# Retiming of the side-task plan: second cross-attention, its layer norms, and the late expert-weight preparation

A Trainium2 kernel in raw Bass, reviewed for correctness before it was run.

## The reference

~~~python
import numpy as np
import jax
import jax.numpy as jnp
def _softmax(x, axis=-1):
    return jax.nn.softmax(x, axis=axis)
def _gelu(x):
    return jax.nn.gelu(x, approximate=True)
def _silu(x):
    return jax.nn.silu(x)
def _sigmoid(x):
    return jax.nn.sigmoid(x)
def _layernorm(x, axis=-1, eps=1e-05):
    m = jnp.mean(x, axis=axis, keepdims=True)
    v = jnp.var(x, axis=axis, keepdims=True)
    return (x - m) / jnp.sqrt(v + eps)
def _scatter_add(tgt, idx, src, axis=0):
    return tgt.at[idx].add(src)
def _segment_sum(src, seg, n):
    return jax.ops.segment_sum(src, seg, n)
kernel_name = 'mk_flamingo_gated_d2_seqx_r4_57d6a2'
def setup_inputs(seed: int=0):
    np.random.seed(seed)
    _w = jnp.asarray
    def _rec_inputs():
        import jax
        import jax.numpy as jnp
        _rk = jax.random.key(seed)
        x = -0.000125 + 0.9999 * jax.random.normal(jax.random.fold_in(_rk, 1), (8, 512, 512), jnp.float32)
        _lenS = 512 - jax.random.randint(jax.random.fold_in(_rk, 7), (8,), 0, max(1, 512 // 4) + 1, jnp.int32)
        _lenS2 = 64 - jax.random.randint(jax.random.fold_in(_rk, 8), (8,), 0, max(1, 64 // 4) + 1, jnp.int32)
        _ctx_2048P = jax.random.normal(jax.random.fold_in(_rk, 11), (8, 16, 512), jnp.float32)
        _ctx_2048c = jax.random.dirichlet(jax.random.fold_in(_rk, 511), 0.3 * jnp.ones((16,), jnp.float32), (8, 64))
        _ctx_2048t = jnp.einsum('bsk,bkd->bsd', _ctx_2048c, _ctx_2048P)
        _ctx_2048t = _ctx_2048t * jax.lax.rsqrt(jnp.mean(jnp.square(_ctx_2048t)) + 1e-12) * 0.953939
        ctx_2048 = -1.52775e-05 + 0.999936 * (_ctx_2048t + 0.3 * jax.random.normal(jax.random.fold_in(_rk, 611), (8, 64, 512), jnp.float32))
        _validS = jnp.arange(512)[None, :] < _lenS[:, None]
        _validS2 = jnp.arange(64)[None, :] < _lenS2[:, None]
        _causal = jnp.tril(jnp.ones((512, 512), dtype=bool))
        mask_BxS2_bk0 = jnp.logical_not(jnp.broadcast_to(_validS2[:, :], (8, 64)))
        _g = jax.random.normal(jax.random.fold_in(_rk, 9001), (2, 2), jnp.float32)
        _g = jnp.sign(_g) * jnp.maximum(jnp.abs(_g), 1.0) + (_g == 0) * 1.0
        g_xattn = _g[0]
        g_ffn = _g[1]
        return (x, ctx_2048, mask_BxS2_bk0, g_xattn, g_ffn)
    x, ctx_2048, mask_BxS2_bk0, g_xattn, g_ffn = _rec_inputs()
    def _L0_xattn_setup():
        import jax, jax.numpy as jnp
        import numpy as np
        EPS = 1e-06
        NUM_HEADS = 16
        def _feature_map(x):
            return jnp.where(x > 0, x + 1.0, jnp.exp(x))
        key = jax.random.key(seed)
        ks = jax.random.split(key, 7)
        B, L, S, D = (4, 1024, 1024, 512)
        sc = 1.0 / np.sqrt(D)
        return {'query': jax.random.normal(ks[0], (B, L, D), jnp.float32), 'kv': jax.random.normal(ks[1], (B, S, D), jnp.float32), 'Wq': jax.random.normal(ks[2], (D, D), jnp.float32) * sc, 'Wg': jax.random.normal(ks[3], (D, D), jnp.float32) * sc, 'bg': jnp.ones((D,), jnp.float32), 'Wkv': jax.random.normal(ks[4], (2 * D, D), jnp.float32) * sc, 'Wo': jax.random.normal(ks[5], (D, D), jnp.float32) * sc}
    _L0_xattn_all = _L0_xattn_setup()
    _L0_xattn_in = {k: v for k, v in _L0_xattn_all.items() if k in ('Wq', 'Wg', 'bg', 'Wkv', 'Wo')}
    del _L0_xattn_all
    def _L0_ffn_setup():
        import jax, jax.numpy as jnp
        import numpy as np
        L, N, E, H, K = (512, 8, 512, 2048, 8)
        key = jax.random.key(seed)
        ks = jax.random.split(key, 6)
        return {'x': jax.random.normal(ks[0], (L, N, E), dtype=jnp.float32), 'proj1': jax.random.normal(ks[1], (H, E), dtype=jnp.float32) * 0.02, 'proj1_bias': jax.random.normal(ks[2], (H,), dtype=jnp.float32) * 0.02, 'proj2': jax.random.normal(ks[3], (E, H), dtype=jnp.float32) * 0.02, 'proj2_bias': jax.random.normal(ks[4], (E,), dtype=jnp.float32) * 0.02, 'gate_w': jax.random.normal(ks[5], (E, K), dtype=jnp.float32)}
    _L0_ffn_all = _L0_ffn_setup()
    _L0_ffn_in = {k: v for k, v in _L0_ffn_all.items() if k in ('proj1', 'proj1_bias', 'proj2', 'proj2_bias', 'gate_w')}
    del _L0_ffn_all
    def _L1_xattn_setup():
        import jax, jax.numpy as jnp
        import numpy as np
        key = jax.random.key(seed)
        k1, k2, k3 = jax.random.split(key, 3)
        B, S, D, M = (8, 512, 512, 128)
        hidden_states = jax.random.normal(k1, (B, S, D), dtype=jnp.float32)
        memory_tokens = jax.random.normal(k2, (B, M, D), dtype=jnp.float32)
        memory_mask = jax.random.randint(k3, (B, M), 0, 2).astype(jnp.bool_)
        return {'hidden_states': hidden_states, 'memory_tokens': memory_tokens, 'memory_mask': memory_mask}
    _L1_xattn_all = _L1_xattn_setup()
    _L1_xattn_in = {k: v for k, v in _L1_xattn_all.items() if k in ()}
    del _L1_xattn_all
    def _L1_ffn_setup():
        import jax, jax.numpy as jnp
        import numpy as np
        TOP_K = 8
        NUM_GROUPS = 8
        key = jax.random.key(seed)
        ks = jax.random.split(key, 6)
        T_B, T_S, H, I, E, G = (1, 512, 512, 192, 32, NUM_GROUPS)
        hidden_states = jax.random.normal(ks[0], (T_B, T_S, H), dtype=jnp.float32)
        gate_weight = jax.random.normal(ks[1], (E, H), dtype=jnp.float32) * 0.02
        gate_up_proj = jax.random.normal(ks[2], (E, 2 * I, H), dtype=jnp.float32) * 0.02
        down_proj = jax.random.normal(ks[3], (E, H, I), dtype=jnp.float32) * 0.02
        merge_groups = jax.random.randint(ks[4], (E,), 0, G, dtype=jnp.int64)
        merge_groups = merge_groups.at[:G].set(jnp.arange(G, dtype=jnp.int64))
        dominant_experts = jax.random.randint(ks[5], (G,), 0, E, dtype=jnp.int64)
        return {'hidden_states': hidden_states, 'gate_weight': gate_weight, 'gate_up_proj': gate_up_proj, 'down_proj': down_proj, 'merge_groups': merge_groups, 'dominant_experts': dominant_experts}
    _L1_ffn_all = _L1_ffn_setup()
    _L1_ffn_in = {k: v for k, v in _L1_ffn_all.items() if k in ('gate_weight', 'gate_up_proj', 'down_proj', 'merge_groups', 'dominant_experts')}
    del _L1_ffn_all
    return {'x': x, 'ctx_2048': ctx_2048, 'mask_BxS2_bk0': mask_BxS2_bk0, 'g_xattn': g_xattn, 'g_ffn': g_ffn, 'L0_xattn_Wq': _L0_xattn_in['Wq'], 'L0_xattn_Wg': _L0_xattn_in['Wg'], 'L0_xattn_bg': _L0_xattn_in['bg'], 'L0_xattn_Wkv': _L0_xattn_in['Wkv'], 'L0_xattn_Wo': _L0_xattn_in['Wo'], 'L0_ffn_proj1': _L0_ffn_in['proj1'], 'L0_ffn_proj1_bias': _L0_ffn_in['proj1_bias'], 'L0_ffn_proj2': _L0_ffn_in['proj2'], 'L0_ffn_proj2_bias': _L0_ffn_in['proj2_bias'], 'L0_ffn_gate_w': _L0_ffn_in['gate_w'], 'L1_ffn_gate_weight': _L1_ffn_in['gate_weight'], 'L1_ffn_gate_up_proj': _L1_ffn_in['gate_up_proj'], 'L1_ffn_down_proj': _L1_ffn_in['down_proj'], 'L1_ffn_merge_groups': _L1_ffn_in['merge_groups'], 'L1_ffn_dominant_experts': _L1_ffn_in['dominant_experts']}
def reference(x, ctx_2048, mask_BxS2_bk0, g_xattn, g_ffn, L0_xattn_Wq, L0_xattn_Wg, L0_xattn_bg, L0_xattn_Wkv, L0_xattn_Wo, L0_ffn_proj1, L0_ffn_proj1_bias, L0_ffn_proj2, L0_ffn_proj2_bias, L0_ffn_gate_w, L1_ffn_gate_weight, L1_ffn_gate_up_proj, L1_ffn_down_proj, L1_ffn_merge_groups, L1_ffn_dominant_experts):
    import jax
    import jax.numpy as jnp
    def _L0_xattn_ref(query, kv, Wq, Wg, bg, Wkv, Wo):
        import jax, jax.numpy as jnp
        import numpy as np
        EPS = 1e-06
        NUM_HEADS = 16
        def _feature_map(x):
            return jnp.where(x > 0, x + 1.0, jnp.exp(x))
        B, L, D = query.shape
        S = kv.shape[1]
        H = NUM_HEADS
        hd = D // H
        q = query @ Wq.T
        gate = jax.nn.sigmoid(query @ Wg.T + bg)
        kvp = kv @ Wkv.T
        k, v = jnp.split(kvp, 2, axis=-1)
        q = _feature_map(q.reshape(B, L, H, hd).transpose(0, 2, 1, 3))
        k = _feature_map(k.reshape(B, S, H, hd).transpose(0, 2, 1, 3))
        v = v.reshape(B, S, H, hd).transpose(0, 2, 1, 3)
        kv_summary = jnp.einsum('bhsd,bhse->bhde', k, v)
        k_sum = k.sum(axis=-2)
        z = 1.0 / (jnp.einsum('bhld,bhd->bhl', q, k_sum)[..., None] + EPS)
        attn = jnp.einsum('bhld,bhde->bhle', q, kv_summary) * z
        attn = attn.transpose(0, 2, 1, 3).reshape(B, L, D)
        out = attn * gate @ Wo.T
        return out
    def _L0_ffn_ref(x, proj1, proj1_bias, proj2, proj2_bias, gate_w):
        import jax, jax.numpy as jnp
        import numpy as np
        L, N, E, H, K = (512, 8, 512, 2048, 8)
        dst = jnp.argmax(jnp.einsum('lne,ek->lnk', x, gate_w), axis=-1)
        h = jax.nn.gelu(jnp.einsum('lne,he->lnh', x, proj1) + proj1_bias, approximate=False)
        out = jnp.einsum('lnh,eh->lne', h, proj2) + proj2_bias
        del dst
        return out
    def _L1_xattn_ref(hidden_states, memory_tokens, memory_mask):
        import jax, jax.numpy as jnp
        import numpy as np
        B, S, D = hidden_states.shape
        scale = 1.0 / jnp.sqrt(jnp.asarray(D, hidden_states.dtype))
        scores = jnp.einsum('bsd,bmd->bsm', hidden_states, memory_tokens) * scale
        neg_inf = jnp.asarray(-1e+30, scores.dtype)
        scores = jnp.where(memory_mask[:, None, :], scores, neg_inf)
        attn = jax.nn.softmax(scores, axis=-1)
        readout = jnp.einsum('bsm,bmd->bsd', attn, memory_tokens)
        valid_b = jnp.any(memory_mask, axis=-1)
        out = jnp.where(valid_b[:, None, None], readout, jnp.zeros_like(readout))
        return out
    def _L1_ffn_ref(hidden_states, gate_weight, gate_up_proj, down_proj, merge_groups, dominant_experts):
        import jax, jax.numpy as jnp
        import numpy as np
        TOP_K = 8
        NUM_GROUPS = 8
        B, S, H = hidden_states.shape
        G = dominant_experts.shape[0]
        x = hidden_states.reshape(-1, H)
        logits = jnp.einsum('th,eh->te', x, gate_weight)
        probs = jax.nn.softmax(logits.astype(jnp.float32), axis=-1).astype(logits.dtype)
        top_val, top_idx = jax.lax.top_k(probs, TOP_K)
        top_val = top_val / jnp.sum(top_val, axis=-1, keepdims=True)
        sel_group = merge_groups[top_idx]
        onehot = jax.nn.one_hot(sel_group, G, dtype=top_val.dtype)
        w_tg = jnp.einsum('tk,tkg->tg', top_val, onehot)
        gu = gate_up_proj[dominant_experts]
        dn = down_proj[dominant_experts]
        h = jnp.einsum('th,goh->tgo', x, gu)
        gate, up = jnp.split(h, 2, axis=-1)
        act = jax.nn.silu(gate) * up
        y = jnp.einsum('tgi,ghi->tgh', act, dn)
        out = jnp.einsum('tg,tgh->th', w_tg, y)
        return out.reshape(B, S, H)
    x = x + jnp.tanh(g_xattn[0]) * _L0_xattn_ref(_layernorm(x, axis=-1), ctx_2048, L0_xattn_Wq, L0_xattn_Wg, L0_xattn_bg, L0_xattn_Wkv, L0_xattn_Wo)
    x = x + jnp.tanh(g_ffn[0]) * _L0_ffn_ref(_layernorm(x, axis=-1), L0_ffn_proj1, L0_ffn_proj1_bias, L0_ffn_proj2, L0_ffn_proj2_bias, L0_ffn_gate_w)
    x = x + jnp.tanh(g_xattn[1]) * _L1_xattn_ref(_layernorm(x, axis=-1), ctx_2048, mask_BxS2_bk0)
    x = x + jnp.tanh(g_ffn[1]) * _L1_ffn_ref(_layernorm(x, axis=-1), L1_ffn_gate_weight, L1_ffn_gate_up_proj, L1_ffn_down_proj, L1_ffn_merge_groups, L1_ffn_dominant_experts)
    return x
_drawn_inputs = setup_inputs
def setup_inputs(seed=0):
    import zlib
    import numpy as np
    out = dict(_drawn_inputs(seed))
    spreads = {'g_ffn': (-1.0, 0.6), 'L0_xattn_bg': (1.0, 0.6)}
    factors = {'L0_xattn_Wq': 7.965,
     'L0_ffn_proj1_bias': 8.0,
     'L0_ffn_proj2_bias': 4.607,
     'L1_ffn_gate_weight': 8.0,
     'L1_ffn_gate_up_proj': 5.568,
     'L1_ffn_down_proj': 5.603}
    for name, (base, spread) in spreads.items():
        noise = np.random.default_rng([zlib.crc32(name.encode()), seed]).standard_normal(out[name].shape)
        drawn = base * np.exp(spread * noise) if base else spread * noise
        out[name] = jnp.asarray(drawn.astype(out[name].dtype))
    for name, factor in factors.items():
        out[name] = (out[name] * factor).astype(out[name].dtype)
    return out
~~~

## The kernel before

This version passed the check below.

Parts that the change does not touch are left out, as marked.

~~~python
import concourse.bass as bass
import concourse.mybir as mybir
F32 = mybir.dt.float32
F16 = mybir.dt.float16
I32 = mybir.dt.int32
U32 = mybir.dt.uint32
U8 = mybir.dt.uint8
ALU = mybir.AluOpType
ACT = mybir.ActivationFunctionType
AX = mybir.AxisListType
P = 128
NB, TOK, D = 8, 512, 512
NT = TOK // P
NC = D // P
CTX = 64
HD = 32
HPT = P // HD
HID = 2048
NH = HID // P
NE, NG, INTER = 32, 8, 192
GR = NG * INTER
NR = GR // P
Y_SCALE = 512.0
W_TOP = 2.0 ** 14
F_TOP = 2.0 ** 12
A_TOP = 2.0 ** 15
P_SCALE = 2.0 ** 14
EXP_BITS = 0x7F800000
TINY = 2.0 ** -100
NORM2 = 516.0
NW = P + HPT
PASSES = ((0, 0), (0, 1), (1, 0))
NPASS = 3 * NC
F_A11, F_A12, F_A22, F_S2, F_S3, F_S4, F_S1 = range(7)
T_1, T_4, T_3, T_2 = range(4)
HT = TOK // 2
NQ = NR // 2
Q_EARLY = 5
SIZE = {"q": NC, "g": NC, "o": NC, "1": NH, "2": NH, "gate": NR, "up": NR, "d": NR, "s": 4 * NQ, "gw": 1}
GROUPS = ([("both", n, t) for n in "qgo" for t in range(NC)]
          + [(how, n, t) for n in ("1", "2") for how in ("max", "col") for t in range(SIZE[n])]
          + [("max", n, t) for n in ("gate", "up", "d") for t in range(NR)]
          + [("col", "s", t) for t in range(4 * Q_EARLY)]
          + [("both", "gw", 0)])
N_D = len(GROUPS)
GROUPS += ([("col", "d", t) for t in range(4)] + [("col", "s", t) for t in range(4 * Q_EARLY, 4 * NQ)]
           + [("col", "d", t) for t in range(4, NR)])
W_OF = {(n, t): w for w, (how, n, t) in enumerate(GROUPS) if how != "max"}
COL0 = {"q": 0, "g": 4, "o": 8, "1": 12, "2": 40, "gate": 0, "up": 12, "d": 24, "gw": 36}
BOUNDED = ("1", "gate", "up")
N_O = 12
N_B = N_O + 4 * NH
def place(w):
    if w >= N_D:
        return 8 + w - N_D
    return w if w < 2 * NC else w % 4
def signal(w):
    return (w - N_D) % 8 if w >= N_D else place(w)
def before_in_place(w):
    return w - (2 * NC if w < 3 * NC else 4)
class Once:
    def __init__(self, eng):
        self.eng, self.seen = eng, {}
    def wait_ge(self, sem, v):
        if v > self.seen.get(sem.name, 0):
            self.eng.wait_ge(sem, v)
            self.seen[sem.name] = v
class Plan:
    def __init__(self, ring):
        self.steps, self.nth, self.count = [], {}, {}
        self.ring, self.turn = ring, 0
        self.bank, self.former, self.latest = {}, {}, {}
    def add(self, kind, *key, banks=0, at=None):
        step = (kind, *key)
        assert step not in self.nth, step
        self.count[kind] = self.count.get(kind, 0) + 1
        self.nth[step] = self.count[kind]
        self.steps.append(step)
        for i in range(banks):
            b = self.ring[self.turn % len(self.ring)]
            self.turn += 1
            self.use(step, i, b)
        if at is not None:
            self.use(step, 0, at)
    def use(self, step, i, b):
        self.bank[step, i] = b
        self.former[step, i] = self.latest.get(b)
        self.latest[b] = (step, i)
def in_blocks(i):
    ph, b = i
    return ph == "F" and b > 0
def make_plan():
    P_ = Plan(list(range(8)))
    add = P_.add
    load, pre, post = [0], [0], [0]
    late, scaled, formed = [], set(), set()
    def flush():
        due = late[:]
        late.clear()
        for f in due:
            f()
    def weight_loads():
        while load[0] < N_D and (load[0] < 2 * NC or post[0] > max(before_in_place(load[0]), load[0] - 4 * NC)):
            was = before_in_place(load[0])
            if was >= 0 and GROUPS[was][1] == "s" and was not in formed:
                break
            add("wload", load[0])
            load[0] += 1
    def weights(upto=N_D):
        flush()
        if post[0] >= upto:
            return
        if pre[0] < min(upto, load[0]):
            weight_loads()
            how, name, t = GROUPS[pre[0]]
            if how != "col":
                add("wmax", pre[0])
                if t == SIZE[name] - 1:
                    add("all", name)
                    late.append(lambda: after_max(name))
            pre[0] += 1
        if post[0] < pre[0]:
            w = post[0]
            how, name, t = GROUPS[w]
            if how == "max":
                post[0] += 1
            elif name == "s":
                if "gate" in scaled and "up" in scaled:
                    forms(w)
                    post[0] += 1
            elif name in scaled:
                add("wsplit", w)
                late.append(lambda: add("wlo", w))
                post[0] += 1
        weight_loads()
    def after(k, f):
        late.append(f if k == 0 else lambda: after(k - 1, f))
    def forms(w):
        add("fsplit", w)
        late.append(lambda: add("flo", w))
        if GROUPS[w][2] % 2:
            after(1, lambda: add("fhi", w))
            def done():
                add("flo2", w)
                formed.update((w - 1, w))
            after(2, done)
    def after_max(name):
        add("pow", name)
        scaled.add(name)
        if name in BOUNDED:
            add("bound", name)
        if name in ("2", "d"):
            add("half", name)
            after(6, lambda: add("hscale", name))
    def weights_until(n):
        while post[0] < n:
            weights(n)
        while late:
            flush()
    def block_tasks(i):
        def stats(ts):
            for t in ts:
                add("stat", i, t)
            if NT - 1 in ts:
                add("rs", i)
        def tile(t):
            add("norm", i, t)
            add("block", i, t)
            add("bstore", i, t)
            if t == NT - 1:
                add("bload", i)
        def whole(cs):
            for c in cs:
                add("whole", i, c)
        return ([lambda: stats((0, 1)), lambda: stats((2, 3))] + [lambda t=t: tile(t) for t in range(NT)]
                + [None] * 3 + [lambda: whole((0, 1)), lambda: whole((2, 3)), None])
    def ln_tasks(i, apart=False):
        if in_blocks(i):
            return block_tasks(i)
        if i[0] in "LM":
            return second_tasks(i)
        def stat(t):
            add("stat", i, t)
            if t == NT - 1:
                add("rs", i)
        def step(t):
            if t > 1:
                add("turn", i, t - 2, banks=1)
            if t < NT:
                add("norm", i, t)
        whole = [lambda: [stat(t) for t in range(NT)]]
        return ([lambda t=t: stat(t) for t in range(NT)] if apart else whole) + [lambda t=t: step(t) for t in range(NT + 2)]
    def second_tasks(i):
        ph, b = i
        gap, wide = [None] if b > 0 else [], [None] * (2 * (b == 0))
        def stats(ts):
            def go():
                for t in ts:
                    add("stat", i, t)
                if NT - 1 in ts:
                    add("rs", i)
            return go
        def norm(t):
            return lambda: add("norm", i, t)
        def turn(t, nxt=None):
            def go():
                add("turn" if ph == "L" else "mturn", i, t, banks=1)
                if nxt is not None:
                    add("norm", i, nxt)
            return go
        begin = [stats((0, 1)), stats((2, 3)), None]
        if ph == "L":
            return begin + [norm(0), norm(1), None, turn(0, 2), *gap, turn(1, 3), *gap, turn(2), *gap, turn(3), None]
        def sums(p):
            return [lambda: add("tsum", b, p), lambda: add("tsum2", b, p), lambda: add("thi", b, p), lambda: add("tlo", b, p)]
        def both(f, g):
            def go():
                f()
                g()
            return go
        s0, s1 = sums(0), sums(1)
        def step(kind):
            return lambda: add(kind, b)
        return begin + [norm(0), norm(2), None, turn(0, 1), *gap, turn(2, 3), None, *s0, turn(1), *gap, turn(3), None, None, *wide,
                        both(lambda: add("router", b, banks=1), s1[0]), both(step("rexp"), s1[1]),
                        both(step("rout2"), s1[2]), both(step("rout3"), s1[3]), step("rout4"), step("rout5")]
    add("kvload")
    add("xload0")
    add("vload")
    weight_loads()
    norms = ln_tasks(("A", 0), apart=True)
    def norm(k=1):
        for _ in range(k):
            norms.pop(0)()
    def seen(k=1):
        for _ in range(k):
            how, name, t = GROUPS[pre[0]]
            add("wmax", pre[0])
            pre[0] += 1
            if t == NC - 1:
                add("all", name)
    def split(name):
        for _ in range(NC):
            add("wsplit", post[0])
            late.append(lambda w=post[0]: add("wlo", w))
            post[0] += 1
        weight_loads()
    for t in range(4):
        add("kvk", t, banks=1)
    norm(4)
    for t in range(4):
        add("kmin", t)
        if t < 2:
            norm()
        else:
            seen()
        add("kphi", t)
        if t > 1:
            seen()
    add("kvv", 0, banks=1)
    norm(2)
    add("kvv", 1, banks=1)
    add("pow", "q")
    split("q")
    add("keysv", 0)
    norm(2)
    flush()
    add("ctxmax")
    add("all", "c")
    add("kvv", 2, banks=1)
    seen(2)
    add("keysv", 1)
    seen(2)
    add("kvv", 3, banks=1)
    add("keysv", 2)
    add("pow", "g")
    split("g")
    add("small")
    add("xload", "A", 1)
    for j in range(NC):
        add("q", 0, j, banks=1)
        flush()
        if j == 0:
            add("keysv", 3)
        else:
            seen()
    scaled.update("qg")
    add("consts")
    add("xload", "A", 2)
    norms = ln_tasks(("A", 1), apart=True)
    for j in range(NC):
        add("gate", 0, j, banks=1)
        norm()
    add("vmax")
    add("all", "v")
    add("all", "b1")
    seen()
    for t in range(4):
        add("kvsum", t, banks=4)
        norm()
    add("pow", "v")
    for t in range(NT):
        if t < 2:
            norm()
        add("numden", 0, t, banks=2)
    add("pow", "o")
    scaled.add("o")
    owed = [0.0]
    rate = [(N_B - post[0] + 6) / (7 * 12.0), N_B]
    def some():
        flush()
        owed[0] += rate[0]
        while owed[0] >= 1:
            weights(rate[1])
            owed[0] -= 1
    for b in range(1, NB):
        norms = ln_tasks(("A", b + 1) if b + 1 < NB else ("F", 0), apart=True)
        for j in range(NC):
            add("q", b, j, banks=1)
            add("att", b - 1, j, banks=1)
            if j > 0:
                add("attlo", b - 1, j - 1)
            if b == 1:
                weights(N_O)
            else:
                some()
        for j in range(NC):
            add("gate", b, j, banks=1)
            if b == 2 and j == 3:
                add("tables")
                late.append(lambda: add("pow", "c"))
            if j == 0:
                add("attlo", b - 1, NT - 1)
            if b == NB - 1 and j > 0:
                add("numden", b, j - 1, banks=2)
            for _ in range(2 if j < 2 else 1):
                norms.pop(0)()
            some()
        if b == 1:
            weights_until(N_O)
            add("oscale")
        for t in range(NT):
            norms.pop(0)()
            add("out", b - 1, t, banks=1)
            if b < NB - 1:
                add("numden", b, t, banks=2)
            else:
                if t == 0:
                    add("numden", b, NT - 1, banks=2)
                add("att", b, t, banks=1)
                if t > 0:
                    add("attlo", b, t - 1)
            some()
        add("xstore", "A", b - 1)
        if b + 2 < NB:
            add("xload", "A", b + 2)
        else:
            add("xload", "F", b + 2 - NB)
    add("attlo", NB - 1, NT - 1)
    for t in range(NT):
        add("out", NB - 1, t, banks=1)
        some()
    add("xstore", "A", NB - 1)
    add("b2")
    weights_until(N_B)
    P_.ring, P_.turn = [4, 5, 6, 7], 0
    add("bias", 0)
    total = NB * NH
    owed[0] = 0.0
    rate[:] = [(N_D - post[0] + 6) / ((NB - 1) * 2.0 * NH - 12 * (NB - 1) - 8), N_D]
    side = []
    def beside():
        flush()
        f = side.pop(0) if side else None
        if f:
            f()
        else:
            some()
    def first_tasks(b):
        def split():
            add("cxsplit", b)
            if b + 1 < NB:
                add("cxload", b + 1)
        return [*ln_tasks(("L", b))[:2], split]
    def attention_tasks(b):
        L, M = ln_tasks(("L", b)), ln_tasks(("M", b))
        def both(f, g):
            def go():
                f()
                g()
            return go
        def read(t):
            return lambda: add("read", b, t, banks=1)
        def step(kind):
            return lambda: add(kind, b)
        def gsum():
            add("gsum", b, banks=1)
            if b == 0:
                add("gload", 0)
                add("gload", 1)
        ahead = [None] * (5 if b < 2 else 0)
        one, more, wide = [None], [None] * (b > 1), [None] * (2 * (b == 0))
        first = first_tasks(b) if b != 1 else []
        return [*ahead, *first, *L[3:], lambda: add("scores", b, banks=1), None, step("sexp"), step("soft2"),
                step("soft3"), None, *wide, *[None] * (b == 1), lambda: add("pturn", b, banks=1), None, None, read(0), read(1), read(2), *more, read(3), *M,
                *more, *wide, *one, lambda: add("rturn", b, banks=1), *one, gsum]
    for J in range(total + 2):
        if J < total:
            b, j = divmod(J, NH)
            add("up", b, j, banks=1)
            if J == total - 1:
                for t in range(4):
                    add("wload", W_OF["d", t])
            beside()
            if side and J >= total - NH:
                beside()
        if J >= 2:
            bd, jd = divmod(J - 2, NH)
            add("down", bd, jd)
            if jd == NH - 1:
                for t in range(NT):
                    add("res2", bd, t)
                if bd == NB - 1:
                    while side:
                        f = side.pop(0)
                        if f:
                            f()
                add("xstore", "F", bd)
                if 0 < bd < NB - 2:
                    add("xload", "F", bd + 2)
                elif bd == NB - 2:
                    add("xload", "E", 0)
            elif J < total:
                if jd == 1 and bd + 1 < NB:
                    if bd == 0:
                        add("xload", "F", 2)
                    side += ln_tasks(("F", bd + 1)) + [lambda b=bd + 1: add("bias", b)]
                elif jd == 1:
                    weights_until(N_D)
                    add("cxload", 0)
                    side += attention_tasks(0) + first_tasks(1)
                elif bd == NB - 1 and jd == 8:
                    add("xload", "E", 1)
            beside()
            for _ in range(2):
                if side and J >= total - NH:
                    beside()
    while side:
        f = side.pop(0)
        if f:
            f()
    P_.ring, P_.turn = [7], 0
    total = NB * NR
    finer = []
    def finish_weights():
        at_slot = {}
        def put(k, kind, w):
            at_slot.setdefault(k, []).append((kind, w))
        for t in range(NR):
            k = (0, 3, 11, 17, 27, 30, 34, 38, 41, 44, 47, 50)[t]
            put(k, "wsplit", W_OF["d", t])
            put(k + 1, "wlo", W_OF["d", t])
            if t >= 4:
                put((11, 19)[t // 4 - 1], "wload", W_OF["d", t])
        s0 = W_OF["s", 4 * Q_EARLY]
        for i in range(4):
            put(0 if i < 2 else 5, "wload", s0 + i)
        for i, k in ((0, 19), (2, 25)):
            put(k, "fsplit", s0 + i)
            put(k + 1, "flo", s0 + i)
            put(k + 1, "fsplit", s0 + i + 1)
            put(k + 2, "flo", s0 + i + 1)
            put(k + 5, "fhi", s0 + i + 1)
            put(k + 6, "flo2", s0 + i + 1)
        def portion(k):
            def go():
                for kind, w in at_slot.get(k, []):
                    add(kind, w)
            return go
        return [portion(k) for k in range(max(at_slot) + 1)] + [lambda: add("xload", "E", 2)]
    def apart():
        f = side.pop(0) if side else None
        if f:
            f()
        f = finer.pop(0) if finer else None
        if f:
            f()
        group_load()
    due = []
    def group_load():
        if due and ("gsum", due[0] // NR) in P_.nth:
            add("gload", due.pop(0))
    def down(d, ts):
        if not 0 <= d < total:
            return
        bd, jd = divmod(d, NR)
        add("dn", d, ts)
        if jd == NR - 1:
            for t in ts:
                add("res3", bd, t)
            if ts[-1] == NT - 1 and bd < NB - 1:
                add("xstore", "E", bd)
    for s in range(total + 3):
        b, j = divmod(s, NR)
        if s < total:
            if j == 0 and b == 0:
                finer = finish_weights()
            if j == 0 and b + 1 < NB:
                assert not side
                side = attention_tasks(b + 1)
        if 1 <= s <= total:
            add("mix", s - 1)
            if s + 1 < total:
                due.append(s + 1)
                group_load()
        if s < total:
            add("p16", s, at=4)
        apart()
        down(s - 3, (0,))
        apart()
        if s < total:
            add("p45", s, at=5)
        down(s - 3, (1,))
        apart()
        if 1 <= s <= total:
            add("mhi", s - 1)
        if s < total:
            add("p7", s, at=4)
        down(s - 3, (2,))
        apart()
        if s < total:
            add("p23", s, at=6)
            if j == 5 and 0 < b < NB - 2:
                add("xload", "E", b + 2)
        down(s - 3, (3,))
        apart()
    return P_
def build(nc, x_in, ctx_in, ctx_t, mask_in, gx_in, gf_in, wq, wg, bg, wkv, wo, w1, b1, w2, b2,
          gw, gup, dnp, mg, dom, xa, xb, yscr, gscr, out, stack):
    plan = make_plan()
    nth, bank_of = plan.nth, plan.bank
    KB = 256
    arena = stack.enter_context(nc.sbuf_tensor("arena", [P, 221 * KB], F32))
    def at(kb, words, dt=F32):
        o = int(round(kb * KB))
        v = arena[0:P, o:o + words]
        return v if dt == F32 else v.bitcast(dt)
    def pair(kb, k, n):
        w = k * n // 2
        r = "p (k n) -> p k n"
        return (at(kb, w, F16).rearrange(r, k=k), at(kb + w / KB, w, F16).rearrange(r, k=k))
    w1T, w2T = pair(0, NC, HID), pair(32, NH, D)
    wkvT = at(0, NC * 2 * D).rearrange("p (c n) -> p c n", c=NC)
    ctxT = at(16, NC * NB * CTX).rearrange("p (c n) -> p c n", c=NC)
    phik = [at(24 + 2 * t, D) for t in range(4)]
    expk = [at(32 + 2 * i, D) for i in range(2)]
    vaug = [[at(36 + (2 * t + h) * NC * NW / KB, NC * NW).rearrange("p (j n) -> p j n", j=NC) for h in range(2)]
            for t in range(4)]
    gate_s = [at(56 + 2 * i, TOK) for i in range(2)]
    prod_s = [at(60 + 2 * i, TOK) for i in range(2)]
    u_s = [at(46 + i, HT) for i in range(2)]
    macth_s = [pair(k, 1, TOK) for k in (180, 134, 219)]
    wqT, wgT, woT = pair(64, NC, D), pair(72, NC, D), pair(80, NC, D)
    kvs = at(88, NB * NC * NW).rearrange("p (b j n) -> p b j n", b=NB, j=NC)
    forms_of = [[at(k + 7 * i, 7 * 256, F16).rearrange("p (c f n) -> p c f n", c=2, f=7) for i in range(2)]
                for k in (64, 78, 92, 106, 120, 24)]
    phi = at(112, NC * TOK).rearrange("p (c n) -> p c n", c=NC)
    tg = at(120, NC * TOK).rearrange("p (c n) -> p c n", c=NC)
    dn_all = at(0, NR * D, F16).rearrange("p (k i n) -> p k i n", i=2, n=D)
    dnT = (dn_all[:, :, 0, :], dn_all[:, :, 1, :])
    xsl = [at(k, NT * D).rearrange("p (t n) -> p t n", t=NT) for k in (136, 144, 128, 48)]
    yT = [pair(152, NC, TOK), pair(160, NC, TOK)]
    aT = yT[1]
    yn_s = [at(168 + 2 * i, D) for i in range(2)]
    yb_s = [at(207 + 2 * i, D) for i in range(2)]
    ybuf = at(207, NC * TOK // 2)
    gsum_s = ybuf[:, 0:TOK]
    tT = [[at(k + 4 * i, 1024, F16).rearrange("p (f n) -> p f n", f=8) for i in range(2)] for k in (211, 172)]
    yraw = at(207 + 4, NC * TOK).rearrange("p (c n) -> p c n", c=NC)
    h_s = [at(172 + 2 * i, TOK) for i in range(2)]
    hh_s = [pair(176 + 2 * i, 1, TOK) for i in range(3)]
    attw = [at(176 + 2 * i, TOK).rearrange("p (j n) -> p j n", j=NC) for i in range(2)]
    stg = [at(182 + 2 * i, D) for i in range(4)] + [at(52.5 + 2 * i, D) for i in range(4)]
    stg += [at(k + 2 * i, D) for k in (24, 38, 16, 136) for i in range(4)]
    top = [190.0]
    def small(words, dt=F32):
        o = top[0]
        top[0] += (words + 7) // 8 * 8 / KB
        assert top[0] <= 207
        return at(o, words, dt)
    ident = small(P)
    ident16 = small(P // 2, F16)
    att_s = [at(106 + 2 * i, D) for i in range(3)] + [small(D)]
    gb2 = att_s[3]
    gw_s = [gb2, small(TOK)]
    bmask, ones = at(63, NW), at(62, P)
    masku = at(61, NB * CTX // 4, U8)
    maskf = small(NB * CTX)
    chi, clo = small(D // 2, F16), small(D // 2, F16)
    craw = at(182, D)
    cT = [at(184 + i / 2, NC * CTX // 2, F16).rearrange("p (c s) -> p c s", c=NC) for i in range(2)]
    sco = at(185, NT * CTX).rearrange("p (t s) -> p t s", t=NT)
    pcat = at(186, NT * P // 2, F16).rearrange("p (t s) -> p t s", t=NT)
    pT = at(187, TOK // 2, F16)
    wTs = [at(188 + i, TOK // 2, F16) for i in range(2)]
    prob = at(185, NT * NE).rearrange("p (t s) -> p t s", t=NT)
    prep = at(185.5, NT * NE).rearrange("p (t s) -> p t s", t=NT)
    wcat = small(NT * P // 2, F16).rearrange("p (t s) -> p t s", t=NT)
    of_group = small(P // 2, F16)
    ctr = small(NC * CTX).rearrange("p (c s) -> p c s", c=NC)
    bgT, b1T = small(NC), small(NH)
    inv = {n: small(1) for n in ("q", "g", "1", "gate", "up", "gw")}
    wmax = small(64)
    gains, tanhg = small(4), small(4)
    stats = small(NT * 6).rearrange("p (t s) -> p t s", t=NT)
    mv = small(NT * 2).rearrange("p (t s) -> p t s", t=NT)
    vs, rs, nhalf = small(NT), small(NT), small(NT)
    onesP = small(P)
    halfm = small(2)
    msum = small(NB)
    mneg = small(CTX)
    r4 = [small(NT) for _ in range(6)]
    top8 = small(NT * 8).rearrange("p (t s) -> p t s", t=NT)
    st_c, st_r = small(1), small(1)
    zd16, zr16 = small(16), small(16)
    sc = {k: small(1) for k in ("mq", "mg", "mo", "m1", "m2", "mgate", "mup", "md", "mgw", "mc", "mv", "mb1", "b1",
                                "bgate", "bup", "sq", "sg", "so", "s1", "s2", "sgate", "sup", "sd", "sgw", "sc", "to", "t1",
                                "td", "kd", "c_o", "c_2", "c_d", "u0", "u1", "u2", "u3", "ti")}
# ... lines 629 to 631 left out
    bank = [stack.enter_context(nc.psum_tensor(f"bank{i}", [P, 512], F32)) for i in range(8)]
# ... lines 633 to 652 left out
    def sem(name):
        return stack.enter_context(nc.semaphore(name))
# ... lines 655 to 691 left out
    SOFT, ROUT = 13, 21
    C_MS, C_ID, C_ALL = 8, 9, 20
# ... lines 694 to 700 left out
    SUMS = ("p1", "p5", "p7", "p45", "p23")
    def c_nth(s, which):
        return len(SUMS) * s + 1 + SUMS.index({"p16": "p1"}.get(which, which))
    def freed(step, i):
        kind, n = step[0], nth[step]
        if kind == "turn":
            return y_lo, n
        if kind == "q":
# ... lines 709 to 723 left out
        if kind == "up":
            return gelu, n
        if kind == "scores":
            return soft, SOFT * (n - 1) + 4
        if kind == "pturn":
# ... lines 729 to 731 left out
        if kind == "router":
            return rout, ROUT * (n - 1) + 1
        if kind == "rturn":
            return r_copied, n
        if kind == "mturn":
            return mt_copy, n
        if kind in ("p16", "p45", "p7", "p23"):
            return c_ok, c_nth(n - 1, kind)
        assert kind == "gsum"
        return gs_ok, n
    x_slot = {("A", b): b % 3 for b in range(NB)}
# ... lines 743 to 755 left out
    def pieces(w):
# ... lines 757 to 766 left out
        if name == "s":
            q, k = divmod(t, 4)
            c = (0, 2, 1, 3)[k]
            for off, o in ((0, 0), (INTER, 256)):
                r = q * 256
                while r < (q + 1) * 256:
                    gg, i0 = divmod(r, INTER)
                    n = min(INTER - i0, (q + 1) * 256 - r)
                    found.append((s[:, o + r - q * 256:o + r - q * 256 + n], gg,
                                  lambda reg, i0=i0, n=n, off=off: gup[bass.ds(reg, 1), c * P:(c + 1) * P,
                                                                       off + i0:off + i0 + n].rearrange("o r n -> (o r) n")))
                    r += n
            return found
        if name in ("gate", "up"):
            off, c, r0 = (INTER if name == "up" else 0), t // 3, (t % 3) * D
            r = r0
            while r < r0 + D:
                gg, i0 = divmod(r, INTER)
                n = min(INTER - i0, r0 + D - r)
                found.append((s[:, r - r0:r - r0 + n], gg,
                              lambda reg, i0=i0, n=n: gup[bass.ds(reg, 1), c * P:(c + 1) * P, off + i0:off + i0 + n]
                              .rearrange("o r n -> (o r) n")))
                r += n
            return found
        r = t * P
        while r < (t + 1) * P:
            gg, i0 = divmod(r, INTER)
            n = min(INTER - i0, (t + 1) * P - r)
            found.append((s[r - t * P:r - t * P + n, :], gg,
                          lambda reg, i0=i0, n=n: dnp[bass.ds(reg, 1), i0:i0 + n, :].rearrange("o r n -> (o r) n")))
            r += n
        return found
# ... lines 799 to 807 left out
    def y_ready(w, i):
# ... lines 809 to 812 left out
        else:
            w.wait_ge(y_lo, nth["turn", i, NT - 1])
    def bcast(v):
        return v.partition_broadcast(P)
    def sync_program(e):
        w = Once(e)
        regs = {}
        for step in plan.steps:
# ... lines 821 to 919 left out
            elif kind == "b2":
                w.wait_ge(a_turned, nth["att", NB - 1, NT - 1])
                e.dma_start(gb2, bcast(b2)).then_inc(b2_in, 16)
            elif kind == "gsum":
                b = step[1]
                w.wait_ge(gs_ok, nth[step])
# ... lines 926 to 952 left out
    def pool_program(e):
# ... lines 954 to 982 left out
        for step in plan.steps:
# ... lines 984 to 1019 left out
            elif kind == "bias":
                b = step[1]
                x = xsl[x_slot["F", b]]
                w.wait_ge(gb2_ok, 1)
                w.wait_ge(yn_ok, nth["norm", ("F", b), NT - 1])
                for t in range(NT):
                    e.tensor_tensor(x[:, t, :], x[:, t, :], gb2, ALU.add).then_inc(bias_ok)
# ... lines 1027 to 1096 left out
    def tensor_program(e):
# ... lines 1098 to 1125 left out
        for step in plan.steps:
            kind, n = step[0], nth[step]
            if kind == "turn":
                w.wait_ge(const, C_ID)
                m = nth[("norm", *step[1:])]
                w.wait_ge(yn_ok, m)
                turn4(step, yn_s[(m - 1) % 2], y_turned)
            elif kind == "mturn":
                m = nth[("norm", *step[1:])]
                w.wait_ge(yn_ok, m)
                turn4(step, yn_s[(m - 1) % 2], mt_mm)
# ... lines 1137 to 1205 left out
            elif kind == "down":
# ... lines 1207 to 1210 left out
                for t in range(NT):
# ... lines 1212 to 1219 left out
                    if t == NT - 1 or j == NH - 1:
                        m.then_inc(down_mm)
            elif kind == "scores":
                b = step[1]
                k = bank_free(step)
# ... lines 1225 to 1249 left out
            elif kind == "router":
# ... lines 1251 to 1262 left out
                m.then_inc(r_mm)
            elif kind == "rturn":
                k = bank_free(step)
                v16 = bank[k][:, :].bitcast(F16)
# ... lines 1267 to 1290 left out
            elif kind == "p23":
# ... lines 1292 to 1295 left out
                product(bank[k][:, HT:TOK], j, F_S4, yT[b % 2], 2, HT).then_inc(p23_mm)
            elif kind == "gsum":
                b = step[1]
                k = bank_free(step)
# ... lines 1300 to 1335 left out
    yn_read = {nth[step]: (b_ok, nth[("block", *step[1:])]) if in_blocks(step[1]) else
               (mt_mm, nth[("mturn", *step[1:])]) if step[1][0] == "M" else (y_turned, nth[("turn", *step[1:])])
               for step in plan.steps if step[0] == "norm"}
    def y_of(i):
        return yT[0] if i[0] == "A" else yT[i[1] % 2]
    def scalar_program(e):
        w = Once(e)
        for step in plan.steps:
            kind, n = step[0], nth[step]
            if kind == "turn":
                _, i, t = step
                w.wait_ge(y_turned, n)
# ... lines 1348 to 1414 left out
            elif kind == "cxsplit":
# ... lines 1416 to 1421 left out
                e.activation(cT[0][:, :, :], ctr, ACT.Copy, scale=sc["sc"]).then_inc(c_hi)
            elif kind == "sexp":
                w.wait_ge(soft, SOFT * (n - 1) + 7)
                e.activation(sco[:, :, :], sco[:, :, :], ACT.Exp).then_inc(sc_exp)
# ... lines 1426 to 1481 left out
            elif kind == "p23":
# ... lines 1483 to 1485 left out
                e.activation(gate_s[s % 2], gate_s[s % 2], ACT.Silu, scale=inv["gate"]).then_inc(silu)
            elif kind == "gsum":
                w.wait_ge(gs_mm, n)
                w.wait_ge(cd_ok, 1)
# ... lines 1490 to 1498 left out
    def vector_program(e):
# ... lines 1500 to 1515 left out
        for step in plan.steps:
# ... lines 1517 to 1531 left out
            elif kind == "rs":
                w.wait_ge(bn2, NT * n)
                e.tensor_scalar(vs, mv[:, :, 1], 1e-5, Y_SCALE ** -2, ALU.add, ALU.mult).then_inc(var_ok)
            elif kind == "norm":
                _, i, t = step
                ph, b = i
# ... lines 1538 to 1541 left out
                e.tensor_scalar(yn_s[(n - 1) % 2], x[:, t, :], mv[:, t, 0:1], rs[:, t:t + 1], ALU.subtract,
                                ALU.mult).then_inc(yn_ok)
            elif kind == "turn":
                _, i, t = step
                hi, lo = y_of(i)
# ... lines 1547 to 1550 left out
            elif kind == "block":
                _, i, t = step
                m = nth["norm", i, t]
                w.wait_ge(yn_ok, m)
                if n > 2:
# ... lines 1556 to 1767 left out
            elif kind == "cxsplit":
# ... lines 1769 to 1775 left out
                e.scalar_tensor_tensor(out=cT[1][:, :, :], in0=ctr, scalar=sc["sc"], in1=cT[0][:, :, :], op0=ALU.mult,
                                       op1=ALU.subtract).then_inc(c_lo)
            elif kind == "scores":
                b = step[1]
                v = bank[bank_of[step, 0]][:, 0:NT * CTX].rearrange("p (t s) -> p t s", t=NT)
# ... lines 1781 to 1801 left out
                e.tensor_tensor(sco[:, :, :], sco[:, :, :], r4[0].unsqueeze(2).to_broadcast([P, NT, CTX]),
                                ALU.subtract).then_inc(soft)
            elif kind == "soft2":
                k0 = SOFT * (n - 1)
                w.wait_ge(sc_exp, n)
# ... lines 1807 to 1875 left out
            elif kind == "rout5":
# ... lines 1877 to 1891 left out
                e.tensor_tensor(wcat[:, :, NE:2 * NE], prob[:, :, :], wcat[:, :, 0:NE], ALU.subtract).then_inc(rout)
            elif kind == "rturn":
                b = step[1]
                w.wait_ge(r_turned, n)
# ... lines 1896 to 1945 left out
_NAMES = ["x", "ctx_2048", "ctx_2048_turned", "mask_BxS2_bk0", "g_xattn", "g_ffn", "L0_xattn_Wq", "L0_xattn_Wg", "L0_xattn_bg",
# ... lines 1947 to 1949 left out
_TURNED = {"ctx_2048_turned", "L0_xattn_Wq", "L0_xattn_Wg", "L0_xattn_Wkv", "L0_xattn_Wo", "L0_ffn_proj1", "L0_ffn_proj2",
           "L1_ffn_gate_weight", "L1_ffn_gate_up_proj", "L1_ffn_down_proj"}
def kernel(**inputs):
# ... lines 1953 to 1959 left out
    for name in _NAMES:
# ... lines 1961 to 1965 left out
        args.append(nc.dram_tensor("in_" + name, v.shape, mybir.dt.from_np(v.dtype), kind="ExternalInput").ap())
    xa = nc.dram_tensor("x_after_attention", (NB, TOK, D), F32, kind="Internal").ap()
    xb = nc.dram_tensor("x_after_ffn", (NB, TOK, D), F32, kind="Internal").ap()
    yscr = nc.dram_tensor("normalised_blocks", (2, TOK, D), F32, kind="Internal").ap()
    gscr = nc.dram_tensor("group_weights", (NB, NG, TOK), F32, kind="Internal").ap()
    out = nc.dram_tensor("out", (NB, TOK, D), F32, kind="ExternalOutput").ap()
# ... lines 1972 to 1976 left out
~~~

## The change

The change evens out the work placed beside the matmul streams at the handover from the first FFN to the grouped FFN. The first two normalised tiles of batch 1 are prepared with that batch's statistics, before the expert phase begins. Idle slots are added around the sums, transposes and router of batches 0 and 1. The last expert weight forms start five slots earlier.

~~~diff
--- before.py
+++ after.py
@@ -191,9 +191,9 @@
         whole = [lambda: [stat(t) for t in range(NT)]]
         return ([lambda t=t: stat(t) for t in range(NT)] if apart else whole) + [lambda t=t: step(t) for t in range(NT + 2)]
     def second_tasks(i):
         ph, b = i
-        gap, wide = [None] if b > 0 else [], [None] * (2 * (b == 0))
+        gap, wide, calm = [None] if b > 0 else [], [None] * (2 * (b == 0)), [None] * (2 * (b == 1))
         def stats(ts):
             def go():
                 for t in ts:
                     add("stat", i, t)
@@ -220,9 +220,9 @@
             return go
         s0, s1 = sums(0), sums(1)
         def step(kind):
             return lambda: add(kind, b)
-        return begin + [norm(0), norm(2), None, turn(0, 1), *gap, turn(2, 3), None, *s0, turn(1), *gap, turn(3), None, None, *wide,
+        return begin + [None] * (b == 0) + [norm(0), norm(2), None, turn(0, 1), *gap, turn(2, 3), None, *s0, *calm, turn(1), *gap, turn(3), None, None, *wide,
                         both(lambda: add("router", b, banks=1), s1[0]), both(step("rexp"), s1[1]),
                         both(step("rout2"), s1[2]), both(step("rout3"), s1[3]), step("rout4"), step("rout5")]
     add("kvload")
     add("xload0")
@@ -380,9 +380,10 @@
         def split():
             add("cxsplit", b)
             if b + 1 < NB:
                 add("cxload", b + 1)
-        return [*ln_tasks(("L", b))[:2], split]
+        L = ln_tasks(("L", b))
+        return [*L[:2], split, *L[3:5]]
     def attention_tasks(b):
         L, M = ln_tasks(("L", b)), ln_tasks(("M", b))
         def both(f, g):
             def go():
@@ -397,14 +398,14 @@
             add("gsum", b, banks=1)
             if b == 0:
                 add("gload", 0)
                 add("gload", 1)
-        ahead = [None] * (5 if b < 2 else 0)
+        ahead = [None] * (5 if b == 0 else 6 if b == 1 else 0)
         one, more, wide = [None], [None] * (b > 1), [None] * (2 * (b == 0))
         first = first_tasks(b) if b != 1 else []
-        return [*ahead, *first, *L[3:], lambda: add("scores", b, banks=1), None, step("sexp"), step("soft2"),
+        return [*ahead, *first, *L[5:], lambda: add("scores", b, banks=1), None, step("sexp"), step("soft2"),
                 step("soft3"), None, *wide, *[None] * (b == 1), lambda: add("pturn", b, banks=1), None, None, read(0), read(1), read(2), *more, read(3), *M,
-                *more, *wide, *one, lambda: add("rturn", b, banks=1), *one, gsum]
+                *more, *wide, *wide, *one, lambda: add("rturn", b, banks=1), *one, gsum]
     for J in range(total + 2):
         if J < total:
             b, j = divmod(J, NH)
             add("up", b, j, banks=1)
@@ -464,9 +465,9 @@
                 put((11, 19)[t // 4 - 1], "wload", W_OF["d", t])
         s0 = W_OF["s", 4 * Q_EARLY]
         for i in range(4):
             put(0 if i < 2 else 5, "wload", s0 + i)
-        for i, k in ((0, 19), (2, 25)):
+        for i, k in ((0, 14), (2, 20)):
             put(k, "fsplit", s0 + i)
             put(k + 1, "flo", s0 + i)
             put(k + 1, "fsplit", s0 + i + 1)
             put(k + 2, "flo", s0 + i + 1)
~~~

## The check

The check is the build for the chip, then a run in the instruction-level simulator with its race detector on. The run must end, and the outputs must be finite and agree with the reference within bounds. The ways it can end:

A. it passes
B. a data race: two accesses to the same memory (SBUF, PSUM or DRAM) that nothing orders, a PSUM bank conflict among them
C. a semaphore race: a wait that different increments can meet, or an increment or clear that is not ordered with a wait and can change what the wait sees
D. deadlock or hang: instructions wait on each other for ever, whether the build finds the cycle, the simulator stops, or the run times out
E. NaN or inf turns up in an output or on the way
F. wrong values: finite, but they differ from the reference by more than the check allows
G. a read of memory that was never written or still holds another tile's data, or an access out of bounds
H. the build refuses the kernel: no space, an operand or instruction that the hardware rules do not allow, or a check of the builder such as low-precision accumulation
I. the chip stops the program with an error

## The review, before the run

**Moved norms (`first_tasks`, `L[5:]`).** `begin` has three entries, so `L[3:5]` is `norm(0), norm(1)`. For `b != 1` the concatenation gives the old order. For `b == 1` the two norms follow `attention_tasks(0)`.
- No other norm falls between them and `turn(0, 2)` of batch 1. The ordinals of `norm` are unchanged, so `yn_s[(n - 1) % 2]`, `yn_read` and `yn_ok` still match.
- `yn_s` lies at 168..172 KB, and no other visible buffer covers it. `mv` and `rs` are not rewritten before norms 2 and 3. Safe.

**Slot budget.** Each expert step calls `apart()` five times, giving 60 slots per batch.
- The batch 1 list is now 6+9+6+1+3+4+27+4 = 60. It exactly satisfies `assert not side`.
- `gsum` lands in the last slot, and `group_load()` runs after it in the same `apart()`. `gload` 12 therefore precedes `mix` 12.
- Batches 2 and up keep 58.
- The FFN tail has 65+5 = 70 tasks and 66 pops through `J == 128`. The last four drain in the `while side` loop. Safe.

**PSUM banks.** The added `None` slots only shift ring users. `former` and `freed` recompute the previous owner of each bank.

**Late weight forms.** This is the doubtful place. `place(w)` returns `8 + w - N_D`, so down tiles 0..3 use `stg[8..11]`, which is `at(24)`, `at(26)`, `at(28)` and `at(30)`, 2 KB each. `forms_of[5]` has base 24 and is two 7 KB pieces, 24..31 and 31..38. By analogy with `pair` and `tT`, index `i` appears to select hi and lo. The lo piece for `c = 0` then starts at 31 KB, with `F_A11` at 31..31.5 and `F_A12` at 31.5..32. That is the second half of tile 3's staging row, 30..32 KB.

Slots by tile:

| Work | Slots |
|---|---|
| d0 `wsplit` / `wlo` | 0 / 1 |
| d1 | 3 / 4 |
| d2 | 11 / 12 |
| d3 | 17 / 18 |
| old first form pair | 19, 20, 21, then 24, 25 |
| new first form pair | 14, 15, 16, then 19, 20 |

The old start at 19 is the first slot after d3's `wlo` at 18. The new `fsplit` at 14 and `flo` at 15 and 16 precede d3's split. The raw tile in 30..32 KB is still needed when the lo forms of the sixth quarter are due to be written there.

Two outcomes follow, depending on the waits in the omitted bodies.
- The kernel normally guards reuse with a named step, as in `w.wait_ge(a_turned, nth["att", NB - 1, NT - 1])`. A similar guard on `nth["wlo", W_OF["d", 3]]` would now name a step later in the plan. Every engine walks `plan.steps` in order. `fsplit` would wait for d3's `wlo`, which needs d3's `wsplit`, queued behind that `fsplit` or behind a `flo` that needs it. That is a cycle.
- Without such a guard, `flo` writes 31..32 KB with nothing ordering it against the later reads of d3's split. That is a data race, and d3's weights are damaged.

Escape needs a different inner layout of `forms_of`, or `flo` on an engine that neither `wsplit` nor `wlo` of d3 depends on. No visible line shows either. The diff changes no wait and leaves d3 at 17.

**Other form checks.** The `s` loads stay at slots 0 and 5, ahead of 14 and 20. Their staging at 38..46 KB is clear of the forms. The forms are finished at slot 26, before their apparent first use at step 10 (slot 50). `max(at_slot)` remains 51, so `xload` E 2 keeps its slot. Numerics are untouched.

The place that deserves the least trust is `for i, k in ((0, 14), (2, 20))` against the 17 for tile 3.

Chances: A 12%, B 30%, C 1%, D 48%, E 1%, F 5%, G 1%, H 1%, I 1%.

Forecast: D

## The result

The version deadlocked.

~~~text
DeadlockException: Deadlock detected!
simulate(): machine quiescent with 54 timeline(s) still parked — deadlock:
  core 0 I-16613: parked on DeviceAcquire { device: Engine { engine: PE, component: WAIT_STAGE }, role: OTHER, parts: DeviceParts { mask: 65535, mode: 0 } }
  core 0 I-16613: parked on SemWait { wait: SyncWait { sync_type: semaphore, id: 233, ant_name: Some("c_ok"), wait_mode: sem_ge_imm, wait_value: Some(16), wait_reg: None }, receive_overhead_ns: 29 }
  core 0 I-16614: parked on DeviceAcquire { device: Engine { engine: PE, component: WAIT_STAGE }, role: OTHER, parts: DeviceParts { mask: 65535, mode: 0 } }
  core 0 I-16615: parked on DeviceAcquire { device: Engine { engine: PE, component: WAIT_STAGE }, role: OTHER, parts: DeviceParts { mask: 65535, mode: 0 } }
  core 0 I-16616: parked on DeviceAcquire { device: Engine { engine: PE, component: WAIT_STAGE }, role: OTHER, parts: DeviceParts { mask: 65535, mode: 0 } }
  core 0 I-16617: parked on DeviceAcquire { device: Engine { engine: PE, component: WAIT_STAGE }, role: OTHER, parts: DeviceParts { mask: 65535, mode: 0 } }
  core 0 I-16618: parked on DeviceAcquire { device: Engine { engine: PE, component: WAIT_STAGE }, role: OTHER, parts: DeviceParts { mask: 65535, mode: 0 } }
  core 0 I-16620: parked on DeviceAcquire { device: Engine { engine: PE, component: WAIT_STAGE }, role: OTHER, parts: DeviceParts { mask: 65535, mode: 0 } }
  core 0 I-16621: parked on DeviceAcquire { device: Engine { engine: PE, component: WAIT_STAGE }, role: OTHER, parts: DeviceParts { mask: 65535, mode: 0 } }
  core 0 I-16631: p
~~~

## The repair

A later version passed the same check. Against the failing version:

~~~diff
--- before.py
+++ after.py
@@ -452,23 +452,23 @@
             f()
     P_.ring, P_.turn = [7], 0
     total = NB * NR
     finer = []
     def finish_weights():
         at_slot = {}
         def put(k, kind, w):
             at_slot.setdefault(k, []).append((kind, w))
         for t in range(NR):
-            k = (0, 3, 11, 17, 27, 30, 34, 38, 41, 44, 47, 50)[t]
+            k = (0, 3, 8, 12, 27, 30, 34, 38, 41, 44, 47, 50)[t]
             put(k, "wsplit", W_OF["d", t])
             put(k + 1, "wlo", W_OF["d", t])
             if t >= 4:
-                put((11, 19)[t // 4 - 1], "wload", W_OF["d", t])
+                put((15, 24)[t // 4 - 1], "wload", W_OF["d", t])
         s0 = W_OF["s", 4 * Q_EARLY]
         for i in range(4):
             put(0 if i < 2 else 5, "wload", s0 + i)
         for i, k in ((0, 14), (2, 20)):
             put(k, "fsplit", s0 + i)
             put(k + 1, "flo", s0 + i)
             put(k + 1, "fsplit", s0 + i + 1)
             put(k + 2, "flo", s0 + i + 1)
             put(k + 5, "fhi", s0 + i + 1)
~~~

## Which parts matter

Each of these was run through the same check:

- only the part of the repair at lines 461 to 461 (from `k = (0, 3, 11, 17, 27, 30, 34, 38, 41, 44, 47, 50)[t]`) of the failing version: passed the check
- only the part of the repair at lines 465 to 465 (from `put((11, 19)[t // 4 - 1], "wload", W_OF["d", t])`) of the failing version: deadlocked, as before

## Why

**The fault.** The change moved the late weight forms with `for i, k in ((0, 14), (2, 20)):` and left the splits of the down-projection tiles at `k = (0, 3, 11, 17, 27, ...)`. Tile 3 is split at slot 17, and its `wlo` follows at slot 18. Before the change the first form came at slot 19, after both. Now `fsplit` of the first late tile is at slot 14, its `flo` and the second `fsplit` at 15, and the second `flo` at 16.

**Why the order matters.** `place(w)` gives down tiles 0 to 3 the buffers `stg[8]` to `stg[11]`, at 24, 26, 28 and 30 KB, each 2 KB long. The late quarter uses `forms_of[5]`, whose two 7 KB pieces cover 24 to 31 and 31 to 38 KB. So every one of these tiles must be consumed before the forms overwrite it. Tiles 0 to 2 finish at slots 1, 4 and 12. Tile 3, at 30 to 32 KB, does not finish until 18. Tiles 4 and later are staged at 16 to 24 KB and 136 to 144 KB, outside the forms.

**How the message arises.**
- `c_nth(s, which)` is `len(SUMS) * s + 1 + SUMS.index(...)`, so the awaited 16 is 5·3 + 1 + 0, which is `p16` of step s = 3.
- `freed` hands that value to the next user of bank 4. In plan order that user is `p7` of s = 3, so this is the visible tensor-engine wait that fits.
- Each step has five `apart()` calls, so s = 3 owns slots 15 to 19, and slot 14 is the last of s = 2.
- The plan order is: `p23` of s = 2 (increment 15), slot 14 with `fsplit`, `mix` 2, `p16` of s = 3 (increment 16), slots 15 and 16, `p45`, slot 17 with tile 3's `wsplit`, `p7`, slot 18 with tile 3's `wlo`.
- Batch 1's side task at slot 14 is `None`, so `fsplit` is the only work there.

The reading that fits the message and the runs is that the form step at slot 14 waits for tile 3 to be consumed at slot 17 or 18, so the waiter is earlier in code order than the step it waits for. Every engine program walks `plan.steps` in order, so the engine held at slot 14 never reaches `p16` of s = 3, and increment 16 of `c_ok` is not given. The tensor engine then stops at `p7` of s = 3, and tile 3's split is never reached.

**The repair.** Line 461 moves tile 2 to slot 8 and tile 3 to slot 12, so tile 3's `wlo` is at 13, just ahead of the form at 14. That line alone passes. It cures the fault: the tile is read before its bytes are overwritten, as in the version that passed earlier. Only tile 3 crosses slot 14; tile 2 at 11 and 12 was already in front. Moving tile 3 alone was not run.

Line 465 moves the loads of tiles 4 to 11 from slots 11 and 19 to 15 and 24. Alone it deadlocks as before, and line 461 passes without it, so it is neither needed nor enough to cure the fault. The retimed norms and the added `None` entries remain in the passing versions, so by themselves they do not cause the hang.

**Not settled.** The bodies of `fsplit`, `flo`, `wsplit` and `wlo` are left out, and the message is cut off after its first few entries, all of the tensor engine. Which engine holds the wait, and whether it names tile 3's `wsplit` or `wlo`, is not shown. Increment 16 precedes slot 15, so the message favours a wait at `fsplit` over one at `flo`.

## On a chip

A chip should hang too: on the reading above, the wait is met by work that stands behind it in programs run in order. This rests on the plan order in the code, and on "Debugging Trainium Hangs" in the Trainium skill, which names unsatisfiable semaphore waits as a cause of hangs; no chip run is shown.

## The review in hindsight

The review was right in both the letter and the place. The deciding step was to lay the slots of tile 3 (17 and 18) beside the new form slots (14, 15, 16), after computing from `place(w)`, `stg` and `forms_of[5]` that the lo piece of the forms takes 31 to 32 KB, the second half of tile 3's row.

It then stated, as the first of two outcomes, a cycle that fits the message: "`fsplit` would wait for d3's `wlo`, which needs d3's `wsplit`, queued behind that `fsplit`". The `c_ok` value of 16, the first increment after slot 14, fits that sentence, though whether the guard names `wlo` or `wsplit` is not shown.

The 30% left on a race reflects that the guard itself is in lines left out. Its other checks, the 60 slots for batch 1 and the 70 tasks of the tail, hold when recounted. No real flaw stands out.

## What to carry to other kernels

When a change moves a producer earlier in a static plan that every engine walks in order, list everything that must have finished with the destination bytes, and compare slots before and after the move. A guard that used to name an earlier step can come to name a later one, and the wait can then become a deadlock with no wait edited. Staging buffers that overlay the result area are the first place to look: here one tile out of four crossed the moved step, and moving the tile splits ahead of it was enough.
